# A change to a kernel

A Trainium2 kernel in raw Bass. Each change is traced through the code before it is run; then its result is given, and at the end why.

## The inputs

From the reference program:

~~~python
kernel_name = 'mk_conv_attn_hybrid_d4_conv_nchw1024_r4_e5d30c'
~~~

The reference program's inputs, by name, type and shape:

~~~text
x: float32 [8, 256, 16, 16]
L0_conv_theta_w: float32 [128, 256]
L0_conv_theta_b: float32 [128]
L0_conv_phi_w: float32 [128, 256]
L0_conv_phi_b: float32 [128]
L0_conv_g_w: float32 [128, 256]
L0_conv_g_b: float32 [128]
L0_conv_wz_w: float32 [256, 128]
L0_conv_wz_b: float32 [256]
L0_conv_bn_gamma: float32 [256]
L0_conv_bn_beta: float32 [256]
L1_conv_w1: float32 [64, 256, 1, 1]
L1_conv_peg_w: float32 [64, 1, 3, 3]
L1_conv_peg_b: float32 [64]
L1_conv_w2: float32 [64, 64, 3, 3]
L1_conv_w3: float32 [256, 64, 1, 1]
L1_conv_bn1_g: float32 [64]
L1_conv_bn1_b: float32 [64]
L1_conv_bn1_m: float32 [64]
L1_conv_bn1_v: float32 [64]
L1_conv_bn2_g: float32 [64]
L1_conv_bn2_b: float32 [64]
L1_conv_bn2_m: float32 [64]
L1_conv_bn2_v: float32 [64]
L1_conv_bn3_g: float32 [256]
L1_conv_bn3_b: float32 [256]
L1_conv_bn3_m: float32 [256]
L1_conv_bn3_v: float32 [256]
L2_attn_w_in: float32 [256, 768]
L2_attn_b_in: float32 [768]
L2_attn_w_out: float32 [256, 256]
L2_attn_b_out: float32 [256]
L2_ffn_weight: float32 [256, 256]
L3_attn_w_q: float32 [256, 256]
L3_attn_w_k: float32 [256, 256]
L3_attn_w_v: float32 [256, 256]
L3_attn_w_o: float32 [256, 256]
L3_ffn_We: float32 [8, 256, 256]
L3_ffn_be: float32 [8, 256]
L3_ffn_Wr: float32 [8, 256]
L3_ffn_br: float32 [8]
L3_ffn_Wo: float32 [256, 256]
L3_ffn_bo: float32 [256]
~~~

## The kernel

This version passes the check below. Parts that the changes do not touch are left out, as marked.

~~~python
from contextlib import ExitStack
import concourse.bass as bass
from concourse import mybir
F32 = mybir.dt.float32
BF16 = mybir.dt.bfloat16
I32 = mybir.dt.int32
ALU = mybir.AluOpType
ACT = mybir.ActivationFunctionType
AX = mybir.AxisListType
P = 128
BATCH, CH, IMG = 8, 256, 16
PIX = IMG * IMG
TOK = BATCH * PIX
NC2 = CH // P
INTER = 128
POOLED = PIX // 4
QUART = TOK // 4
WID = 64
PAD = IMG + 2
HEADS, DH = 16, 16
GROUPS = 4
EXPERTS = 8
SLOT = 32
QMAX = 2.0 ** 15 - 1.0
MIN_ABS = 1e-12
# ... lines 26 to 28 left out
EPS = 1e-5
MASKED = -1e30
QUARTERS = (2, 0, 3, 1)
def columns(*fields):
    at, out = 0, {}
    for name, width in fields:
        out[name] = (at, width)
        at += width
    return out, at
FIX, FIX_N = columns(("ident", P), ("ones", P), ("stack", P), ("tie", 2 * EXPERTS),
                     ("low_half", 1), ("half_sign", 1), ("half_shift", 1), ("minus_half", 2))
FIXB, FIXB_N = columns(("ident", P), ("tri0", 4 * P), ("tri1", 2 * P))
# ... lines 41 to 44 left out
                   ("g3", 2), ("b3", 2), ("m3", 2), ("v3", 2))
QUANT = W1["peg_b"][0]
WT, WT_N = columns(("in0", NC2 * 3 * CH), ("out0", NC2 * CH), ("in1", NC2 * 3 * CH), ("out1", NC2 * CH),
                   ("tern", NC2 * CH), ("bv0", CH), ("bo0", CH), ("bq0", NC2), ("bk0", NC2))
WM, WM_N = columns(("We", NC2 * EXPERTS * CH), ("Wr", NC2 * EXPERTS), ("Wo", NC2 * CH), ("be", CH), ("bo", NC2),
                   ("br", 2 * EXPERTS))
UNITS = 3 * GROUPS
RING = 6
OUT_LEAD = 0
BODY = 12
PT_RING = 9
STACKS = 3
LAG = 6
PARTS_OF_MAX = 2
Q_PARTS = (0, 0, 1, 1, 0, 2)
K_PARTS = (0, 1, 0, 1, 2, 0)
STACK = DH * len(Q_PARTS)
MAX_ROWS = PARTS_OF_MAX * HEADS // GROUPS
MAX_AT, BIAS_AT = STACK, STACK + MAX_ROWS
BIAS_ROWS = 6
def attention():
    out = [("S", u, u) for u in range(UNITS)]
    out += [("MS", g, 3 * g + 2) for g in range(GROUPS)]
    out += [("M", g, 3 * g + 4) for g in range(GROUPS)]
    out += [("X", u, u + LAG) for u in range(UNITS)]
    for g in range(GROUPS):
        last = 3 * (g | 1) + LAG
        out += [("O0", g, last + 4), ("O1", g, last + 4), ("OX", g, last + 6)]
    return out
LONG = ("V", "PR", "FF", "E")
FLOW = {
    0: (("LNa", 0, 0, -21), ("LNb", 0, 0, -19), ("XB", 0, 0, -17), ("T", 0, 0, -18), ("Q", 0, 0, -16),
        ("SPLIT", 0, 0, -15), ("K", 0, 0, -15), ("SPLIT", 0, 1, -14), ("V", 0, 0, -14), ("LOAD", 0, 0, -12),
        ("LOAD", 0, 1, -11), ("AT", 0, 0, 22), ("PR", 0, 0, 23), ("LNa", 1, 0, 24), ("LNb", 1, 0, 25),
        ("T", 1, 0, 27), ("FF", 1, 0, 29)),
    2: (("LNa", 2, 0, -21), ("LNb", 2, 0, -19), ("T", 2, 0, -18), ("Q", 2, 0, -16),
        ("SPLIT", 2, 0, -15), ("K", 2, 0, -15), ("SPLIT", 2, 1, -14), ("V", 2, 0, -14), ("LOAD", 2, 0, -12),
        ("LOAD", 2, 1, -11), ("AT", 2, 0, 22), ("PR", 2, 0, 23),
        ("LNa", 3, 0, 24), ("LNb", 3, 0, 25), ("T", 3, 0, 26), ("R", 3, 0, 27), ("RT", 3, 0, 27),
        ("RT", 3, 1, 28), ("RT", 3, 2, 29), ("RT", 3, 3, 30), ("GT", 3, 0, 31),
        ("GB", 3, 0, 32), ("E", 3, 0, 35), ("E", 3, 1, 36), ("E", 3, 2, 37), ("E", 3, 3, 38), ("E", 3, 4, 39),
        ("E", 3, 5, 40), ("E", 3, 6, 41), ("E", 3, 7, 42), ("CT", 3, 0, 44)),
}
AHEAD = {1: 6, 2: 12}
NORM_AHEAD = {1: {"LNa": 9, "LNb": 10}, 2: {"LNa": 15, "LNb": 16}}
BODIES = [(0, b) for b in range(BATCH)] + [(2, b) for b in range(BATCH)]
def body(stage, batch):
    return BODIES.index((stage - stage % 2, batch))
def in_order(engines):
    out = []
    for at, (s, b) in enumerate(BODIES):
        for k, (kind, n, step) in enumerate(attention()):
            if engines == "tensor":
                group = 0.5 if kind in ("O0", "O1") else 0
            else:
                group = 0 if kind in ("S", "MS", "M") else 2
            out.append(((BODY * at + step, group, 0, -at, k), (kind, s, b, n)))
        for k, (kind, stage, n, step) in enumerate(FLOW[s] + ((("PAD", 0, 0, -18),) if at == 0 else ())):
            if step < 0:
                step -= NORM_AHEAD.get(at, {}).get(kind, AHEAD.get(at, 0))
            place = (step, 1) if engines == "tensor" else (step + 1, 1) if kind in LONG else (step, 2)
            out.append(((BODY * at + place[0], place[1], 1, -at, k), (kind, stage, b, n)))
    return [piece for _, piece in sorted(out)]
JOBS = ("S", "M", "X", "OX", "T", "Q", "K", "V", "AT", "PR", "FF", "R", "GT", "GB", "E", "CT")
SETTLED = {"LNa": 2, "MS": 1, "OX": 1, "R": 1, "RT": 3, "E": 1}
def settled(piece):
    return SETTLED.get(piece[0], 0) + (piece[0] == "RT" and piece[3] == 3)
def signals(piece, bank):
    kind, n = piece[0], piece[3]
    out = []
    if kind in JOBS:
        out += [(f"bank_full{bank}", 1), (f"bank_drained{bank}", 1)]
    if kind == "O1":
        out += [(f"bank_full{6 + n % 2}", 1), (f"bank_drained{6 + n % 2}", 1)]
    if kind in SETTLED:
        out.append(("dve_step", settled(piece)))
    out += {"LNa": [("var_ready", 1), ("rstd_ready", 1)], "LNb": [("xn_ready", 1)], "XB": [("x_biased", 1)],
            "MS": [("max_split", 1)], "PAD": [("own_rows", 1), ("padded", 4), ("chosen", 1), ("chosen_spread", 16 * (STACKS - 1))], "CT": [("out_stored", 16)],
            "Q": [("first_ready0", 1)], "K": [("first_ready1", 1)],
            "SPLIT": [(f"second_ready{n}", 1), (f"third_ready{n}", 1), (f"parts_stored{n}", 16)],
            "LOAD": [(f"stack_loaded{n}", 16 * (len(Q_PARTS) + (piece[1] == 0 and n == 0)))],
            "R": [("router_shifted", 1)], "RT": {0: [("router_exp", 1)], 3: [("gates_ready", 1)]}.get(n, [])}.get(kind, [])
    return out
class Counts:
    def __init__(self):
        self.bank, self.after, self.total = {}, {}, {}
        jobs = 0
        for p in in_order("tensor"):
            if p[0] in JOBS:
                self.bank[p] = jobs % RING
                jobs += 1
            self.add(p, [(name, k) for name, k in signals(p, self.bank.get(p)) if name.startswith("bank")])
        for p in in_order("others"):
            self.add(p, [(name, k) for name, k in signals(p, self.bank.get(p)) if not name.startswith("bank")])
    def add(self, piece, signalled):
        for name, k in signalled:
            self.total[name] = self.total.get(name, 0) + k
            self.after[piece, name] = self.total[name]
COUNTS = Counts()
def build(nc, x_in, fix_in, fixb_in, bias_in, w0_in, w1_in, wt_in, wm_in, parts_dram, out):
    ctx = ExitStack()
    with ctx:
        def sb(name, shape, dt=F32, c=ctx):
            return c.enter_context(nc.sbuf_tensor(name, shape, dt))
        def sem(name):
            return ctx.enter_context(nc.semaphore(name))
        ps = ctx.enter_context(nc.psum_tensor("ps", [P, 8, 512], F32))
        fix = sb("fix", [P, FIX_N])
        fixb = sb("fixb", [P, FIXB_N], BF16)
        wt = sb("wt", [P, WT_N])
        wm = sb("wm", [P, WM_N])
        X = sb("X", [P, 2 * BATCH, CH])
        def F(name, lo=0, n=None):
            at, w = FIX[name]
            return fix[:, at + lo:at + lo + (w - lo if n is None else n)]
        def FB(name, lo=0, n=None):
            at, w = FIXB[name]
            return fixb[:, at + lo:at + lo + (w - lo if n is None else n)]
        def T(name, lo=0, n=None):
            at, w = WT[name]
            return wt[:, at + lo:at + lo + (w - lo if n is None else n)]
        def M(name, lo=0, n=None):
            at, w = WM[name]
            return wm[:, at + lo:at + lo + (w - lo if n is None else n)]
        fix_loaded = sem("fix_loaded")
        fixb_loaded = sem("fixb_loaded")
# ... lines 171 to 180 left out
        with ExitStack() as c1:
            def eb(name, shape, dt=F32):
                return sb(name, shape, dt, c1)
# ... lines 184 to 209 left out
            dwq = eb("dwq", [P, 9, P], BF16)
            hp1 = eb("hp1", [P, BATCH, PAD, PAD], BF16)
            hp2 = eb("hp2", [P, BATCH, PAD, PAD], BF16)
            hq3 = eb("hq3", [P, TOK], BF16)
            hi = ys[:, :].bitcast(BF16)
# ... lines 215 to 224 left out
            TURN_BANK = (2, 3, 4, 6, 7, 0, 6, 3)
            FOLD_BANK = (5, 2, 0, 1, 2, 4, 5, 6)
            BE_TURN_BANK, BE_FOLD_BANK = 4, 5
            def expert(e):
                return M("We").rearrange("p (c n) -> p c n", c=NC2)[:, :, e * CH:(e + 1) * CH]
            def A0(name, lo_=0, n=None):
                a_, w_ = W0[name]
                return w0[:, a_ + lo_:a_ + lo_ + (w_ - lo_ if n is None else n)]
            def A1(name, lo_=0, n=None):
                a_, w_ = W1[name]
                return w1[:, a_ + lo_:a_ + lo_ + (w_ - lo_ if n is None else n)]
            cols = iter(range(112))
            def col(n=1):
                c = [next(cols) for _ in range(n)]
                return small[:, c[0]:c[0] + n]
# ... lines 240 to 301 left out
            @block.sync
            def _(sp):
                sp.dma_start(w0[:], w0_in).then_inc(w0_loaded, 16)
                for q in range(4):
                    for c in range(NC2):
                        sp.dma_start(
                            xc[:, c, q * QUART:(q + 1) * QUART].rearrange("p (b n) -> p b n", b=2),
                            x_in[2 * q:2 * q + 2, c * P:(c + 1) * P, :].rearrange("b p n -> p b n"),
                        ).then_inc(x_loaded[q], 16)
                sp.dma_start(fix[:], fix_in).then_inc(fix_loaded, 16)
                sp.dma_start(w1[:], w1_in).then_inc(w1_loaded, 16)
                sp.dma_start(fixb[:], fixb_in.bitcast(BF16)).then_inc(fixb_loaded, 16)
                sp.dma_start(wm[:], wm_in).then_inc(wm_loaded, 16)
                sp.dma_start(wt[:], wt_in).then_inc(wt_loaded, 16)
            @block.gpsimd
            def _(pool):
# ... lines 318 to 324 left out
                def z_deviation(o):
                    pool.wait_ge(z_var, o + 1)
                    pool.tensor_tensor(z_rstd[:, o:o + 1], z_ve[:, o:o + 1], F("minus_half", 0, 1), ALU.pow)\
                        .then_inc(z_pow, 1)
                def add_x(o, n):
                    q = QUARTERS[n]
                    pool.wait_ge(z_scaled, 4 * o + n + 1)
                    x_ = x1[:, o, q * QUART:(q + 1) * QUART]
                    pool.tensor_tensor(x_, x_, xc[:, o, q * QUART:(q + 1) * QUART], ALU.add).then_inc(x1_by_pool, 1)
# ... lines 334 to 340 left out
            def _(pe):
                def turn_expert(e):
                    for hh in range(NC2):
                        for c in range(NC2):
                            mm = pe.transpose(ps[:, TURN_BANK[e], hh * CH + c * P:hh * CH + (c + 1) * P],
                                              expert(e)[:, c, hh * P:(hh + 1) * P], F("ident"))
                    mm.then_inc(fold_turned, 1)
                def fold_expert(e):
                    pe.wait_ge(fold_turned_out, e + 1)
                    for c in range(NC2):
                        for hh in range(NC2):
                            mm = pe.matmul(ps[:, FOLD_BANK[e], c * CH:(c + 1) * CH],
                                           turned_we[e % 3][:, hh * CH + c * P:hh * CH + (c + 1) * P],
                                           M("Wo", hh * CH, CH), start=(hh == 0), stop=(hh == 1))
                    mm.then_inc(fold_done, 1)
# ... lines 356 to 416 left out
                def all_max(k, ready):
                    pe.wait_ge(max_ready, ready)
                    pe.matmul(ps[:, 7, 0:P], gmax[k].broadcast_to([P, P]), F("ident"), start=True, stop=True)\
                      .then_inc(max_rows, 1)
# ... lines 421 to 458 left out
                pe.wait_ge(folded, 9)
                for k, (src, wgt) in enumerate(((hp1, dwq), (hp2, w2q))):
                    for q in range(4):
                        pe.wait_ge(parts_ready, 4 + 4 * k + q + 1)
# ... lines 463 to 484 left out
            def _(act):
                def expert_turned(e):
                    act.wait_ge(fold_turned, e + 1)
                    act.activation(turned_we[e % 3], ps[:, TURN_BANK[e], :], ACT.Copy).then_inc(fold_turned_out, 1)
                def expert_folded(e):
                    act.wait_ge(fold_done, e + 1)
                    act.activation(expert(e), ps[:, FOLD_BANK[e], :].rearrange("p (c n) -> p c n", c=NC2),
                                   ACT.Copy).then_inc(folded, 1)
# ... lines 493 to 517 left out
                def z_to_sbuf(o, q):
                    act.wait_ge(z_done, 4 * o + q + 1)
                    act.activation(z[:, o, q * QUART:(q + 1) * QUART], ps[:, (6 + 4 * o + q) % 8, :], ACT.Identity,
                                   bias=A0("wz_b", o, 1)).then_inc(z_out, 1)
                def scale_z(o, n):
                    sl = slice(QUARTERS[n] * QUART, (QUARTERS[n] + 1) * QUART)
                    act.wait_ge(z_affine, o + 1)
                    act.activation(x1[:, o, sl], z[:, o, sl], ACT.Identity, scale=z_a[:, o:o + 1],
                                   bias=z_b[:, o:o + 1]).then_inc(z_scaled, 1)
# ... lines 527 to 549 left out
                for q in range(4):
                    sl = slice(q * QUART, (q + 1) * QUART)
                    act.activation(r256[:, :, sl], x1[:, :, sl], ACT.Copy, bias=ROUND_256, scale=isc[0]).then_inc(rounded, 1)
                    act.activation(r1[:, :, sl], x1[:, :, sl], ACT.Copy, bias=ROUND_1, scale=isc[0]).then_inc(rounded, 1)
# ... lines 554 to 558 left out
                for k in range(1, 4):
                    act.wait_ge(scale_ready, k + 1)
                    for q in range(4):
                        sl = slice(q * QUART, (q + 1) * QUART)
                        src = ps[:, q, :] if k == 1 else h[:, sl]
                        act.activation(n256[:, sl], src, ACT.Copy, bias=ROUND_256, scale=fac[k]).then_inc(rounded, 1)
                        act.activation(n1[:, sl], src, ACT.Copy, bias=ROUND_1, scale=facn[k]).then_inc(rounded, 1)
                    if k < 3:
                        for q in range(4):
                            sl = slice(q * QUART, (q + 1) * QUART)
                            act.wait_ge(conv_done, 4 * k + q + 1)
                            act.activation(h[:, sl], ps[:, 4 * (2 - k) + q, :], ACT.Relu, bias=bnb[k - 1],
                                           scale=aff_a[k - 1]).then_inc(relu_out, 1)
                for q in range(4):
                    sl = slice(q * QUART, (q + 1) * QUART)
                    for o in range(NC2):
                        act.wait_ge(res_added, 2 * q + o + 1)
# ... lines 576 to 581 left out
            def _(dve):
                steps = [0]
                def settle(ins):
                    steps[0] += 1
                    ins.then_inc(dve_done, 1)
                    dve.wait_ge(dve_done, steps[0])
# ... lines 588 to 611 left out
                def quantised(name, dst):
                    a_, n_ = W1[name]
                    m_, s_ = qbits[:, a_:a_ + n_], qsign[:, a_:a_ + n_]
                    return dve.tensor_tensor(dst, m_, s_, ALU.mult)
# ... lines 616 to 629 left out
                for tap in range(9):
                    op = dve.tensor_scalar(dwq[:, tap, :], F("stack"), pegq[:, tap:tap + 1], None, ALU.mult)
                op.then_inc(wq_ready, 1)
                dve.wait_ge(turned, 1)
                dve.tensor_copy(at[:, 0:2, :].rearrange("p a n -> p (a n)"), ps[:, 0, :]).then_inc(turned_out_dve, 1)
                for k, v_ in enumerate(("v1", "v2", "v3")):
                    dve.tensor_scalar(inv_ve[k], A1(v_), EPS, None, ALU.add).then_inc(bn_ve, 1)
                dve.wait_ge(bn_pow, 3)
# ... lines 638 to 659 left out
                def stats_of(o, quarters):
                    for q in quarters:
                        dve.wait_ge(z_out, 4 * o + q + 1)
                        op = dve.bn_stats(zst[:, o, q, :], z[:, o, q * QUART:(q + 1) * QUART])
                    return op
                def variance(o):
                    settle(dve.bn_aggr(zmv[:, o, :], zst[:, o].rearrange("p a n -> p (a n)")))
                    dve.tensor_scalar(z_ve[:, o:o + 1], zmv[:, o, 1:2], EPS, None, ALU.add).then_inc(z_var, 1)
                def affine_z(o):
                    c = slice(o, o + 1)
                    dve.wait_ge(z_pow, o + 1)
                    settle(dve.tensor_tensor(z_a[:, c], z_rstd[:, c], A0("gamma", o, 1), ALU.mult))
                    settle(dve.tensor_tensor(z_t[:, c], z_a[:, c], zmv[:, o, 0:1], ALU.mult))
                    dve.tensor_tensor(z_b[:, c], A0("beta", o, 1), z_t[:, c], ALU.subtract).then_inc(z_affine, 1)
                def add_x(o, n):
                    q = QUARTERS[n]
                    dve.wait_ge(z_scaled, 4 * o + n + 1)
                    x_ = x1[:, o, q * QUART:(q + 1) * QUART]
                    settle(dve.tensor_tensor(x_, x_, xc[:, o, q * QUART:(q + 1) * QUART], ALU.add))
                def max_x(o, n):
                    q = QUARTERS[n]
                    if n % 2 == 0:
                        dve.wait_ge(x1_by_pool, 2 * o + n // 2 + 1)
                    return dve.tensor_reduce(maxes[0][:, 4 * o + n:4 * o + n + 1], x1[:, o, q * QUART:(q + 1) * QUART],
                                             AX.X, ALU.max, apply_absolute_value=True)
# ... lines 685 to 701 left out
                def scale_of(k, n, acc_scale=None):
                    dve.wait_ge(max_rows, k + 1)
                    settle(dve.tensor_reduce(top[k], ps[:, 7, 0:P], AX.X, ALU.max))
                    if acc_scale is not None:
                        settle(dve.tensor_tensor(scl[k], top[k], acc_scale, ALU.mult))
                        settle(dve.tensor_scalar(scl[k], scl[k], MIN_ABS, 1.0 / QMAX, ALU.max, ALU.mult))
                    else:
                        settle(dve.tensor_scalar(scl[k], top[k], MIN_ABS, 1.0 / QMAX, ALU.max, ALU.mult))
                    settle(dve.reciprocal(isc[k], scl[k]))
                    if acc_scale is not None:
                        settle(dve.tensor_tensor(fac[k], isc[k], acc_scale, ALU.mult))
                    dve.tensor_tensor(facn[k], fac[k], F("low_half"), ALU.mult).then_inc(scale_ready, 1)
                def affine_of(k):
                    if k == 3:
                        settle(dve.tensor_scalar(aff_a[2], inv_g[2], scl[k], None, ALU.mult))
                    else:
                        settle(dve.tensor_tensor(aff_a[k - 1], inv_g[k - 1], scl[k], ALU.mult))
# ... lines 719 to 723 left out
                for q in range(4):
                    sl = slice(q * QUART, (q + 1) * QUART)
                    dve.wait_ge(rounded, 2 * q + 1)
                    settle(dve.tensor_scalar(hi3[:, :, sl], r256[:, :, sl], ROUND_256, None, ALU.subtract))
# ... lines 728 to 731 left out
                for k in range(1, 4):
                    for q in range(4):
                        sl = slice(q * QUART, (q + 1) * QUART)
                        if k == 1:
                            dve.wait_ge(conv_done, q + 1)
# ... lines 737 to 746 left out
                    for q in range(4):
                        sl = slice(q * QUART, (q + 1) * QUART)
                        dve.wait_ge(rounded, 8 * k + 2 * q + 1)
                        settle(dve.tensor_scalar(n256[:, sl], n256[:, sl], F("half_sign"), F("half_shift"),
# ... lines 751 to 759 left out
                for q in range(4):
                    sl = slice(q * QUART, (q + 1) * QUART)
                    for o in range(NC2):
                        n = 2 * q + o
# ... lines 764 to 770 left out
        with ExitStack() as c2:
            def lb(name, shape, dt=F32):
                return sb(name, shape, dt, c2)
# ... lines 774 to 786 left out
            QS = lb("QS", [P, STACKS, HEADS, PIX], BF16)
            KS = lb("KS", [P, STACKS, HEADS, PIX], BF16)
            V = lb("V", [P, STACKS, 2, HEADS, SLOT])
            nmax = lb("nmax", [P, 2, GROUPS, 2, 4])
            nparts = lb("nparts", [P, 2, 2, P], BF16)
            PT = lb("PT", [P, PT_RING, 512])
            OT = lb("OT", [P, 2, PIX])
            chosen = lb("chosen", [P, HEADS // GROUPS], BF16)
            oinv = lb("oinv", [P, 2, 2, 4])
            attn = lb("attn", [P, 2, CH])
# ... lines 797 to 807 left out
            asked = {}
            def wait(eng, name, piece, less=0):
                value = COUNTS.after.get((piece, name)) if piece else None
                if value is not None and value - less > asked.get((id(eng), name), 0):
                    asked[id(eng), name] = value - less
                    eng.wait_ge(sems[name], value - less)
            def bank_number(piece):
                if piece is None:
                    return None
                return 6 + piece[3] % 2 if piece[0] == "O1" else COUNTS.bank.get(piece)
            def full(eng, piece):
                wait(eng, f"bank_full{bank_number(piece)}", piece)
            def drained(eng, piece, less=0):
                wait(eng, f"bank_drained{bank_number(piece)}", piece, less)
            def bank(piece):
                return ps[:, COUNTS.bank[piece], :]
            def drain(piece):
                return sems[f"bank_drained{COUNTS.bank[piece]}"]
            def flat(ap):
                return ap.rearrange("p a n -> p (a n)")
            def which(stage):
                return stage % 2
            def normT(stage, batch):
                return xnT3[:, batch % 2] if stage == 3 else xnT[:, which(stage)]
            def before(piece, by=1):
                return piece[0], piece[1], piece[2] - by, piece[3]
            def previous(kind, stage, batch, n, by=1):
                at = body(stage, batch) - by
                if at < 0:
                    return None
                s, b = BODIES[at]
                return kind, s + stage % 2, b, n
            def stack(stage, batch):
                return body(stage, batch) % STACKS
            def earlier_unit(kind, stage, batch, n, by, per):
                return previous(kind, stage, batch, (n - by) % per, (by - n + per - 1) // per)
            def pt_slot(piece, unit):
                return (UNITS * body(*piece[1:3]) + unit) % PT_RING
            def rows_of(stage):
                return slice(0, BIAS_AT + (BIAS_ROWS if stage == 0 else 0))
            def sync_piece(sp, piece):
                kind, stage, batch, n = piece
                if kind == "SPLIT":
                    wait(sp, f"stack_loaded{n}", previous("LOAD", stage, batch, n))
                    wait(sp, f"third_ready{n}", piece)
                    sp.dma_start(parts_dram[n].rearrange("r (c p) n -> p (r c) n", p=P),
                                 parts[:, n].rearrange("p r c n -> p (r c) n"))\
                        .then_inc(sems[f"parts_stored{n}"], 16)
                if kind == "LOAD":
                    full(sp, previous("X", stage, batch, UNITS - 1, STACKS))
                    wait(sp, f"parts_stored{n}", ("SPLIT", stage, batch, n))
                    for c, r in enumerate((Q_PARTS, K_PARTS)[n]):
                        sp.dma_start((QS, KS)[n][DH * c:DH * (c + 1), stack(stage, batch)]
                                     .rearrange("d (o h) n -> d o (h n)", o=NC2),
                                     parts_dram[n, r].rearrange("(o d h) n -> d o (h n)", o=NC2, d=DH))\
                            .then_inc(sems[f"stack_loaded{n}"], 16)
                    if stage == 0 and n == 0:
                        zeros = fixb_in[P - 1:P, FIXB["tri0"][0]:FIXB["tri0"][0] + 4 * P].bitcast(BF16)
                        sp.dma_start(QS[MAX_AT:MAX_AT + MAX_ROWS, stack(stage, batch)].rearrange("p (a h) n -> p a (h n)", h=2),
                                     zeros.unsqueeze(1).broadcast_to([MAX_ROWS, HEADS // 2, 4 * P]))\
                            .then_inc(sems[f"stack_loaded{n}"], 16)
                if kind == "PAD":
                    wait(sp, "chosen", piece)
                    for k in range(1, STACKS):
                        sp.dma_start(KS[MAX_AT:MAX_AT + MAX_ROWS, k], KS[MAX_AT:MAX_AT + MAX_ROWS, 0])\
                            .then_inc(sems["chosen_spread"], 16)
                if kind == "CT":
                    wait(sp, "out_stored", before(piece))
                    drained(sp, piece)
                    sp.dma_start(out[OUT_LEAD + batch:OUT_LEAD + batch + 1, :, :].rearrange("b (c p) n -> p (b c) n", p=P),
                                 res[:, batch % 2]).then_inc(sems["out_stored"], 16)
            def pool_piece(pool, piece):
                kind, stage, batch, n = piece
                if kind == "LNa":
                    wait(pool, "var_ready", piece)
                    pool.tensor_tensor(rstd[:, which(stage)], ve[:, which(stage)], F("minus_half"), ALU.pow)\
                        .then_inc(sems["rstd_ready"], 1)
                if kind == "XB":
                    wait(pool, "xn_ready", ("LNb", stage, batch, 0))
                    x_ = X[:, 2 * batch:2 * batch + 2, :]
                    pool.tensor_tensor(x_, x_, T("bo0").unsqueeze(1).broadcast_to([P, 2, CH]), ALU.add)\
                        .then_inc(sems["x_biased"], 1)
                if kind == "SPLIT" and (stage, batch) != (0, 0):
                    split(pool, piece)
            def split(eng, piece):
                kind, stage, batch, n = piece
                drained(eng, ("QK"[n], stage, batch, 0))
                second, third = (parts[:, n, r] for r in (1, 2))
                by_row = "p c (m n) -> p (c m) n"
                wait(eng, f"parts_stored{n}", previous(*piece))
                if (stage, batch) == (0, 0):
                    eng.tensor_copy(second, rest[:, n]).then_inc(sems[f"second_ready{n}"], 1)
                else:
                    eng.tensor_tensor(second.rearrange(by_row, n=P), rest[:, n].rearrange(by_row, n=P),
                                      F("ones").unsqueeze(1).broadcast_to([P, NC2 * 2, P]), ALU.mult)\
                       .then_inc(sems[f"second_ready{n}"], 1)
                wait(eng, f"second_ready{n}", piece)
                eng.tensor_tensor(third, rest[:, n], second, ALU.subtract).then_inc(sems[f"third_ready{n}"], 1)
            def tensor_piece(pe, piece):
                kind, stage, batch, n = piece
                par, at = batch % 2, stack(stage, batch)
                if kind in JOBS:
                    drained(pe, piece, 1)
                    d = bank(piece)
                mm = None
                def turn4(src):
                    for c in range(NC2):
                        for t in range(2):
                            mm = pe.transpose(d[:, c * PIX + t * P:c * PIX + (t + 1) * P],
                                              src[:, t, c * P:(c + 1) * P], F("ident"))
                    return mm
                def rows(w, src):
                    for o in range(NC2):
                        for c in range(NC2):
                            mm = pe.matmul(d[:, o * PIX:(o + 1) * PIX], w[:, c, o], src[:, c, :],
                                           start=(c == 0), stop=(c == 1))
                    return mm
                def toks(w, wstep, w_at, src, width=CH):
                    for t in range(2):
                        for c in range(NC2):
                            mm = pe.matmul(d[:, t * width:(t + 1) * width], src[:, c, t * P:(t + 1) * P],
                                           w[:, c * wstep + w_at:c * wstep + w_at + width],
                                           start=(c == 0), stop=(c == 1))
                    return mm
                if kind == "T":
                    wait(pe, "xn_ready", ("LNb", stage, batch, 0))
                    mm = turn4(xn[:, which(stage)])
                if kind in ("Q", "K", "V"):
                    drained(pe, ("T", stage, batch, 0))
                    if piece in (("Q", 0, 0, 0), ("Q", 2, 0, 0)):
                        pe.wait_ge(turned_by_dim, 4 if stage == 0 else 8)
                    w = T("in0" if stage == 0 else "in1")
                    if kind == "V":
                        mm = toks(w, 3 * CH, 2 * CH, normT(stage, batch))
                    else:
                        mm = rows(by_dim[:, stage // 2, "QK".index(kind)], normT(stage, batch))
                if kind == "S":
                    if n == 0:
                        if piece == ("S", *BODIES[0], 0):
                            pe.wait_ge(fixb_loaded, 16)
                            pe.wait_ge(bias_loaded, 32 * STACKS)
                        first_body = ("PAD", *BODIES[0], 0)
                        wait(pe, "padded", first_body)
                        wait(pe, "chosen", first_body)
                        if stack(stage, batch):
                            wait(pe, "chosen_spread", first_body)
                        for k in range(2):
                            wait(pe, f"stack_loaded{k}", ("LOAD", stage, batch, k))
                    g, part = n // 3, n % 3
                    r = rows_of(0) if stage == 0 else slice(0, STACK)
                    if part == 0:
                        pe.matmul(d, FB("ident"), FB("tri0"), start=True, stop=False, skip_group_check=True)
                        for j in range(4):
                            mm = pe.matmul(d[:, j * P:(j + 1) * P], QS[r, at, 4 * g + j, 0:P], KS[r, at, 4 * g + j, 0:P],
                                           start=False, stop=(j == 3), skip_group_check=True)
                    else:
                        pe.matmul(d.rearrange("p (j k n) -> p j k n", j=2, k=2)[:, :, 1, :], FB("ident"),
                                  FB("tri1").rearrange("p (j n) -> p j n", j=2), start=True, stop=False,
                                  skip_group_check=True)
                        for jj in range(2):
                            h = 4 * g + 2 * (part - 1) + jj
                            mm = pe.matmul(d[:, jj * PIX:(jj + 1) * PIX], QS[r, at, h, P:2 * P], KS[r, at, h, :],
                                           start=False, stop=(jj == 1), skip_group_check=True)
                if kind == "M":
                    wait(pe, "max_split", ("MS", *piece[1:]))
                    for t in range(2):
                        mm = pe.matmul(d[:, t * P:(t + 1) * P], nparts[:, n % 2, t], FB("ident"),
                                       start=True, stop=True)
                if kind == "X":
                    g, part = n // 3, n % 3
                    r = rows_of(stage)
                    if part == 0:
                        drained(pe, ("M", stage, batch, g))
                    heads = (0, 1) if part == 0 else (2, 3) if part == 1 else (0, 1, 2, 3)
                    kt = part // 2
                    width = 512 // len(heads)
                    pe.matmul(d.rearrange("p (j n) -> p j n", n=width)[:, :, 0:P], FB("tri0", 0, P),
                              FB("ident").unsqueeze(1).broadcast_to([P, len(heads), P]), start=True, stop=False,
                              skip_group_check=True)
                    for k, j in enumerate(heads):
                        mm = pe.matmul(d[:, k * width:(k + 1) * width], KS[r, at, 4 * g + j, kt * P:(kt + 1) * P],
                                       QS[r, at, 4 * g + j, kt * P:], start=False, stop=(k == len(heads) - 1),
                                       skip_group_check=True)
                if kind == "O0":
                    o = ps[:, 6 + n % 2, :]
                    drained(pe, ("X", stage, batch, 3 * n))
                    drained(pe, ("X", stage, batch, 3 * n + 1))
                    if n == 0:
                        drained(pe, ("V", stage, batch, 0))
                    drained(pe, ("O1", stage, batch, n), 1)
                    for j in range(4):
                        pe.matmul(o[32 * j:32 * j + 32, 0:PIX], V[:, at, 0, 4 * n + j, :],
                                  PT[:, pt_slot(piece, 3 * n + j // 2), (j % 2) * PIX:(j % 2 + 1) * PIX],
# ... lines 1001 to 1027 left out
                if kind == "GT":
                    wait(pe, "gates_ready", ("RT", stage, batch, 3))
                    for t in range(2):
                        mm = pe.transpose(d[:, t * P:(t + 1) * P], gate[:, par, t, :], F("ident"))
# ... lines 1032 to 1047 left out
            def turn_by_dim(act, m):
                by_head = T(("in0", "in1")[m]).rearrange("p (c k o h d) -> p c k o h d", c=NC2, k=3, o=NC2, h=P // DH)
                for k, scale in enumerate((DH ** -0.5, 1.0)):
                    for o in range(NC2):
                        act.activation(by_dim[:, m, k, :, o].rearrange("p c (d h) -> p c d h", d=DH),
                                       by_head[:, :, k, o].rearrange("p c h d -> p c d h"),
                                       ACT.Copy, scale=scale).then_inc(turned_by_dim, 1)
            def scalar_piece(act, piece):
                kind, stage, batch, n = piece
                par = batch % 2
                def copy_out(dst):
                    act.activation(dst, bank(piece), ACT.Copy).then_inc(drain(piece), 1)
                if kind == "T":
                    full(act, piece)
                    full(act, {3: ("E", 3, batch - 2, 7), 1: ("FF", 1, batch - 1, 0)}.get(stage, ("V", stage, batch - 1, 0)))
                    copy_out(flat(normT(stage, batch)))
                if kind in ("Q", "K"):
                    k = "QK".index(kind)
                    full(act, piece)
                    wait(act, f"parts_stored{k}", previous("SPLIT", stage, batch, k))
                    if stage == 0:
                        bias = qk_bias[:, 0 if kind == "Q" else 1]
# ... lines 1070 to 1074 left out
                    op.then_inc(sems[f"first_ready{k}"], 1)
                if kind == "PAD":
                    wait(act, "own_rows", piece)
                    one_per_row = chosen[MAX_AT:MAX_AT + MAX_ROWS, :].unsqueeze(1).unsqueeze(3)
                    act.activation(KS[MAX_AT:MAX_AT + MAX_ROWS, 0].rearrange("p (g h) n -> p g h n", g=GROUPS),
                                   one_per_row.broadcast_to([MAX_ROWS, GROUPS, HEADS // GROUPS, PIX]), ACT.Copy)\
                       .then_inc(sems["chosen"], 1)
                if piece == ("XB", 0, 1, 0):
                    turn_by_dim(act, 1)
                if kind == "M":
                    full(act, piece)
                    act.activation(QS[MAX_AT:MAX_AT + MAX_ROWS, stack(stage, batch), 4 * n:4 * n + 4, :],
                                   bank(piece)[MAX_AT:MAX_AT + MAX_ROWS, 0:PIX].unsqueeze(1)
                                   .broadcast_to([MAX_ROWS, 4, PIX]), ACT.Copy).then_inc(drain(piece), 1)
# ... lines 1089 to 1097 left out
                if kind == "AT":
                    full(act, piece)
                    full(act, ("PR", stage, batch - 1, 0))
                    copy_out(flat(attnT))
                if kind == "RT" and n == 0:
                    wait(act, "router_shifted", ("R", stage, batch, 0))
                    act.activation(lg[:, 5], lg[:, 1], ACT.Exp).then_inc(sems["router_exp"], 1)
                if kind == "GT":
                    full(act, piece)
# ... lines 1107 to 1114 left out
            def pt_free(eng, piece):
                earlier = earlier_unit("X", *piece[1:], PT_RING, UNITS)
                if earlier:
                    full(eng, ("O1", *earlier[1:3], earlier[3] // 3))
            def vector_piece(dve, piece):
# ... lines 1120 to 1122 left out
                def settle(ins):
                    local[0] += 1
                    ins.then_inc(sems["dve_step"], 1)
                    wait(dve, "dve_step", piece, settled(piece) - local[0])
                def rows_of_x():
                    return xt[:, par] if stage == 3 else X[:, 2 * batch:2 * batch + 2, :]
# ... lines 1129 to 1149 left out
                if kind in ("Q", "K"):
                    k = "QK".index(kind)
                    wait(dve, f"first_ready{k}", piece)
                    wait(dve, f"third_ready{k}", previous("SPLIT", stage, batch, k))
                    if stage == 0:
                        bias = qk_bias[:, 0 if kind == "Q" else 1]
# ... lines 1156 to 1161 left out
                if kind == "SPLIT" and (stage, batch) == (0, 0):
                    split(dve, piece)
                if kind == "PAD":
                    dve.wait_ge(fixb_loaded, 16)
                    rows = slice(MAX_AT, MAX_AT + MAX_ROWS)
                    half = MAX_ROWS // PARTS_OF_MAX
                    dve.tensor_tensor(chosen[rows, :], FB("ident", MAX_AT, half)[rows, :],
# ... lines 1169 to 1171 left out
                    pads = V[:].rearrange("p a t h s -> p (a t h) s")
                    dve.memset(pads[:, :, DH + 1:], 0.0).then_inc(sems["padded"], 1)
                    dve.memset(pads[:, :, DH:DH + 1], 1.0).then_inc(sems["padded"], 1)
                if kind == "V":
                    full(dve, piece)
                    full(dve, previous("O1", stage, batch, GROUPS - 1, STACKS))
                    for t in range(2):
                        dst = V[:, stack(stage, batch), t, :, 0:DH]
                        src = bank(piece)[:, t * CH:(t + 1) * CH].rearrange("p (h d) -> p h d", d=DH)
                        if stage == 0:
                            op = dve.tensor_tensor(dst, src, T("bv0").rearrange("p (h d) -> p h d", d=DH), ALU.add)
                        else:
                            op = dve.tensor_copy(dst, src)
# ... lines 1185 to 1193 left out
                if kind == "MS":
                    wait(dve, "padded", ("PAD", *BODIES[0], 0))
                    for part in range(3):
                        drained(dve, ("S", stage, batch, 3 * n + part))
                    full(dve, earlier_unit("M", stage, batch, n, 2, GROUPS))
                    first, second = (nparts[:, n % 2, :, MAX_AT + 4 * r:MAX_AT + 4 * r + 4] for r in range(PARTS_OF_MAX))
                    settle(dve.tensor_copy(first, nmax[:, par, n]))
                    dve.tensor_tensor(second, nmax[:, par, n], first, ALU.subtract).then_inc(sems["max_split"], 1)
                if kind == "OX":
                    full(dve, piece)
                    if n == 0:
                        full(dve, ("AT", stage, batch - 1, 0))
                    o4 = bank(piece)[:, 0:2 * P].rearrange("p (t j s) -> p t j s", t=2, j=4)
                    settle(dve.reciprocal(oinv[:, n % 2], o4[:, :, :, DH]))
                    dve.tensor_tensor(attn[:, :, 4 * DH * n:4 * DH * (n + 1)].rearrange("p t (j d) -> p t j d", j=4),
                                      o4[:, :, :, 0:DH], oinv[:, n % 2].unsqueeze(3).broadcast_to([P, 2, 4, DH]),
                                      ALU.mult).then_inc(drain(piece), 1)
                if kind in ("PR", "FF"):
# ... lines 1212 to 1221 left out
                def wide(v):
                    return v.unsqueeze(2).broadcast_to([P, 2, EXPERTS])
                def first_largest(D, one):
                    settle(dve.scalar_tensor_tensor(C, D, 0.0, F("tie").rearrange("p (t e) -> p t e", t=2),
                                                    ALU.is_equal, ALU.mult))
                    settle(dve.tensor_reduce(m, C, AX.X, ALU.max))
                    settle(dve.tensor_tensor(one, C, wide(m), ALU.is_equal))
                if kind == "R":
# ... lines 1230 to 1233 left out
                    settle(dve.tensor_reduce(l1[:, 0, :], L, AX.X, ALU.max))
                    dve.tensor_tensor(D, L, wide(l1[:, 0, :]), ALU.subtract).then_inc(sems["router_shifted"], 1)
                if kind == "RT" and n == 0:
                    wait(dve, "router_shifted", ("R", stage, batch, 0))
                    first_largest(D, one)
                if kind == "RT" and n == 1:
                    settle(dve.scalar_tensor_tensor(L, one, MASKED, D, ALU.mult, ALU.add))
                    settle(dve.tensor_reduce(m, L, AX.X, ALU.max))
                    settle(dve.tensor_tensor(L, L, wide(m), ALU.subtract))
                if kind == "RT" and n == 2:
                    first_largest(L, two)
                if kind == "RT" and n == 3:
                    wait(dve, "router_exp", ("RT", stage, batch, 0))
                    settle(dve.tensor_tensor(one, one, two, ALU.add))
                    settle(dve.tensor_reduce(su, E, AX.X, ALU.add))
                    settle(dve.reciprocal(m, su))
                    settle(dve.tensor_tensor(one, one, E, ALU.mult))
                    dve.tensor_tensor(gate[:, par, :, 0:EXPERTS], one, wide(m), ALU.mult).then_inc(sems["gates_ready"], 1)
                if kind == "GB":
                    full(dve, piece)
                    full(dve, ("CT", stage, batch - 1, 0))
                    dve.tensor_tensor(flat(acc), bank(piece), flat(xt[:, par]), ALU.add).then_inc(drain(piece), 1)
                if kind == "E":
                    t, e = n // 4, n % 4
                    wait(dve, "gates_ready", ("RT", stage, batch, 3))
                    if e == 0:
                        drained(dve, ("GB", stage, batch, 0))
# ... lines 1261 to 1270 left out
            with nc.Block() as block:
                @block.sync
                def _(sp):
                    for k, stacks in enumerate((QS, KS)):
                        for par in range(STACKS):
                            sp.dma_start(stacks[BIAS_AT:BIAS_AT + BIAS_ROWS, par], bias_in[:, k].bitcast(BF16))\
                              .then_inc(bias_loaded, 16)
                    for piece in in_order("others"):
                        sync_piece(sp, piece)
                    sp.wait_ge(sems["out_stored"], COUNTS.total["out_stored"])
                @block.gpsimd
                def _(pool):
                    for piece in in_order("others"):
                        pool_piece(pool, piece)
                @block.tensor
                def _(pe):
                    pe.wait_ge(prepared, 1)
                    both = WT["bq0"][0]
                    pe.matmul(ps[:, 7, 0:2 * NC2], ident_by_dim[:], wt[:, both:both + 2 * NC2], start=True, stop=True)\
                      .then_inc(bias_turned, 1)
                    for piece in in_order("tensor"):
                        tensor_piece(pe, piece)
                @block.scalar
                def _(act):
                    act.wait_ge(wt_loaded, 16)
                    turn_by_dim(act, 0)
                    act.wait_ge(prepared, 3)
                    for piece in in_order("others"):
                        scalar_piece(act, piece)
                @block.vector
                def _(dve):
                    dve.wait_ge(wt_loaded, 16)
                    dve.tensor_copy(ident_by_dim[:].rearrange("p (d h) -> p d h", d=DH),
                                    F("ident").rearrange("p (h d) -> p d h", d=DH)).then_inc(prepared, 1)
                    dve.wait_ge(bias_turned, 1)
                    dve.tensor_scalar(qk_bias[:, 0], ps[:, 7, 0:NC2], DH ** -0.5, None, ALU.mult).then_inc(prepared, 1)
                    dve.tensor_copy(qk_bias[:, 1], ps[:, 7, NC2:2 * NC2]).then_inc(prepared, 1)
                    dve.wait_ge(prepared, 3)
                    for piece in in_order("others"):
                        vector_piece(dve, piece)
def bf16_bits(np, v):
    u = np.ascontiguousarray(v, np.float32).view(np.uint32)
    return ((u + 0x7FFF + (u >> 16 & 1)) >> 16).astype(np.uint16)
def _fixed(np):
    fix = np.zeros((P, FIX_N), np.float32)
    def put(name, v):
        a, n = FIX[name]
        fix[:, a:a + n] = v
# ... lines 1319 to 1321 left out
    lower = (r >= WID)[:, None]
    put("stack", (r[:, None] % WID) == (r[None, :] % WID))
    put("tie", np.tile(EXPERTS - np.arange(EXPERTS), 2)[None, :])
    put("low_half", lower)
# ... lines 1326 to 1329 left out
    def putb(name, v):
        a, n = FIXB[name]
        fb[:v.shape[0], a:a + n] = v
    tri = np.where(r[None, :] <= r[:, None], 0.0, MASKED)
    putb("ident", np.eye(P))
    putb("tri0", np.tile(tri, (1, 4)))
    putb("tri1", np.tile(tri, (1, 2)))
    def parts(v):
        out, v = [], np.asarray(v, np.float32)
        for _ in range(3):
            h = (bf16_bits(np, v).astype(np.uint32) << 16).view(np.float32)
            out.append(h)
            v = v - h
        return np.stack(out)
    first = 2.0 ** -(2.0 ** -(np.log2(HEADS) - 3))
    slopes = np.asarray([first * first ** h for h in range(HEADS)], np.float32)[:, None]
    where = np.arange(PIX, dtype=np.float32)[None, :]
    all_ = (3, HEADS, PIX)
    bias = np.zeros((BIAS_ROWS, 2, HEADS, PIX), np.float32)
    bias[:3, 0], bias[3:, 0] = np.ones(all_), np.broadcast_to(-where, all_)
    bias[:3, 1], bias[3:, 1] = parts(slopes * where), parts(np.broadcast_to(slopes, all_[1:]))
    return fix, bf16_bits(np, fb), bf16_bits(np, bias)
def kernel(**inputs):
# ... lines 1353 to 1358 left out
    def chunks(w):
        return w.reshape(-1, P, w.shape[1]).transpose(1, 0, 2).reshape(P, -1)
    def cols(vec):
        return vec.reshape(-1, P).T
    def twice(a):
        return np.concatenate([a, a], 0)
    def pack(layout, total, **parts):
        buf = np.zeros((P, total), f32)
        for name, a in parts.items():
            at, n = layout[name]
            buf[:, at:at + n] = a
        return buf
# ... lines 1371 to 1391 left out
    be = np.zeros((P, CH), f32)
    be[:EXPERTS] = v["L3_ffn_be"]
    wm = pack(WM, WM_N, We=chunks(v["L3_ffn_We"].transpose(2, 0, 1).reshape(CH, EXPERTS * CH)),
              Wr=chunks(v["L3_ffn_Wr"].T), Wo=chunks(v["L3_ffn_Wo"].T), be=be, bo=cols(v["L3_ffn_bo"]),
              br=np.tile(v["L3_ffn_br"], 2)[None, :])
# ... lines 1397 to 1401 left out
    args = [nc.dram_tensor(n, a.shape, _mybir.dt.from_np(a.dtype), kind="ExternalInput").ap() for n, a in arrays.items()]
    parts_dram = nc.dram_tensor("parts_dram", (2, 3, CH, PIX), _mybir.dt.bfloat16, kind="Internal").ap()
    out = nc.dram_tensor("out_dram", (OUT_LEAD + BATCH, CH, PIX), _mybir.dt.float32, kind="ExternalOutput").ap()
    build(nc, *args, parts_dram, out)
    r = _run(nc, [arrays], core_ids=[0])
    return r.results[0]["out_dram"][OUT_LEAD:].reshape(BATCH, CH, IMG, IMG)
~~~

## The check

Each version is built for the chip and then run in the instruction-level simulator with its race detector on. The run must end, and the outputs must be finite and agree with the reference within bounds. A version can fail by a data race, a semaphore race, a deadlock, NaN or inf, wrong values, a read of memory that it has not written, or a refusal by the build. The simulator fills memory that was never written with NaN and refuses most reads of bytes that still belong to an earlier tile. The race detector takes semaphore waits and drains, with what follows from them, as order. Queue order serves between TensorE's matmuls and transposes, except in the row-tile case below; on another engine it does not order a compute instruction's write after an earlier compute instruction's read, whatever the distance. It also counts as data races, when nothing orders them, two engines on one PSUM bank and 32-partition quadrant, reads included; two matmuls from different row tiles of one tiling mode into one bank and quadrant; and two Pool instructions in which different Q7 cores both read or both write the same 16 partitions, the cores being counted from each operand's start partition. A wait on an engine's compute instruction covers its earlier compute instructions. Most reads of SBUF or PSUM bytes last written under another tensor's name are refused, padding included.

## Change 1, to the kernel above

~~~diff
--- before.py
+++ after.py
@@ -86,6 +86,7 @@
         ("E", 3, 5, 40), ("E", 3, 6, 41), ("E", 3, 7, 42), ("CT", 3, 0, 44)),
 }
 AHEAD = {1: 6, 2: 12}
+FIRST = (("PAD", 0, 0, -18), ("LATE", 0, 0, -10), ("LATE", 0, 1, -10))
 NORM_AHEAD = {1: {"LNa": 9, "LNb": 10}, 2: {"LNa": 15, "LNb": 16}}
 BODIES = [(0, b) for b in range(BATCH)] + [(2, b) for b in range(BATCH)]
 def body(stage, batch):
@@ -99,7 +100,7 @@
             else:
                 group = 0 if kind in ("S", "MS", "M") else 2
             out.append(((BODY * at + step, group, 0, -at, k), (kind, s, b, n)))
-        for k, (kind, stage, n, step) in enumerate(FLOW[s] + ((("PAD", 0, 0, -18),) if at == 0 else ())):
+        for k, (kind, stage, n, step) in enumerate(FLOW[s] + (FIRST if at == 0 else ())):
             if step < 0:
                 step -= NORM_AHEAD.get(at, {}).get(kind, AHEAD.get(at, 0))
             place = (step, 1) if engines == "tensor" else (step + 1, 1) if kind in LONG else (step, 2)
@@ -123,7 +124,7 @@
             "Q": [("first_ready0", 1)], "K": [("first_ready1", 1)],
             "SPLIT": [(f"second_ready{n}", 1), (f"third_ready{n}", 1), (f"parts_stored{n}", 16)],
             "LOAD": [(f"stack_loaded{n}", 16 * (len(Q_PARTS) + (piece[1] == 0 and n == 0)))],
-            "R": [("router_shifted", 1)], "RT": {0: [("router_exp", 1)], 3: [("gates_ready", 1)]}.get(n, [])}.get(kind, [])
+            "LATE": [("late_loaded", 16 * len(Q_PARTS))], "R": [("router_shifted", 1)], "RT": {0: [("router_exp", 1)], 3: [("gates_ready", 1)]}.get(n, [])}.get(kind, [])
     return out
 class Counts:
     def __init__(self):
@@ -849,6 +850,7 @@
                 kind, stage, batch, n = piece
                 if kind == "SPLIT":
                     wait(sp, f"stack_loaded{n}", previous("LOAD", stage, batch, n))
+                    wait(sp, "late_loaded", previous("LATE", stage, batch, n))
                     wait(sp, f"third_ready{n}", piece)
                     sp.dma_start(parts_dram[n].rearrange("r (c p) n -> p (r c) n", p=P),
                                  parts[:, n].rearrange("p r c n -> p (r c) n"))\
@@ -856,16 +858,14 @@
                 if kind == "LOAD":
                     full(sp, previous("X", stage, batch, UNITS - 1, STACKS))
                     wait(sp, f"parts_stored{n}", ("SPLIT", stage, batch, n))
-                    for c, r in enumerate((Q_PARTS, K_PARTS)[n]):
-                        sp.dma_start((QS, KS)[n][DH * c:DH * (c + 1), stack(stage, batch)]
-                                     .rearrange("d (o h) n -> d o (h n)", o=NC2),
-                                     parts_dram[n, r].rearrange("(o d h) n -> d o (h n)", o=NC2, d=DH))\
-                            .then_inc(sems[f"stack_loaded{n}"], 16)
+                    loads(sp, piece, f"stack_loaded{n}", 0, NC2 if body(stage, batch) else 1)
                     if stage == 0 and n == 0:
                         zeros = fixb_in[P - 1:P, FIXB["tri0"][0]:FIXB["tri0"][0] + 4 * P].bitcast(BF16)
                         sp.dma_start(QS[MAX_AT:MAX_AT + MAX_ROWS, stack(stage, batch)].rearrange("p (a h) n -> p a (h n)", h=2),
                                      zeros.unsqueeze(1).broadcast_to([MAX_ROWS, HEADS // 2, 4 * P]))\
                             .then_inc(sems[f"stack_loaded{n}"], 16)
+                if kind == "LATE":
+                    loads(sp, piece, "late_loaded", 1, NC2)
                 if kind == "PAD":
                     wait(sp, "chosen", piece)
                     for k in range(1, STACKS):
@@ -876,6 +876,14 @@
                     drained(sp, piece)
                     sp.dma_start(out[OUT_LEAD + batch:OUT_LEAD + batch + 1, :, :].rearrange("b (c p) n -> p (b c) n", p=P),
                                  res[:, batch % 2]).then_inc(sems["out_stored"], 16)
+            def loads(sp, piece, name, first, last):
+                kind, stage, batch, n = piece
+                heads = slice(first * HEADS // NC2, last * HEADS // NC2)
+                for c, r in enumerate((Q_PARTS, K_PARTS)[n]):
+                    sp.dma_start((QS, KS)[n][DH * c:DH * (c + 1), stack(stage, batch), heads]
+                                 .rearrange("d (o h) n -> d o (h n)", o=last - first),
+                                 parts_dram[n, r].rearrange("(o d h) n -> d o (h n)", o=NC2, d=DH)[:, first:last])\
+                        .then_inc(sems[name], 16)
             def pool_piece(pool, piece):
                 kind, stage, batch, n = piece
                 if kind == "LNa":
@@ -953,6 +961,8 @@
                             wait(pe, "chosen_spread", first_body)
                         for k in range(2):
                             wait(pe, f"stack_loaded{k}", ("LOAD", stage, batch, k))
+                    if n == UNITS // 2:
+                        wait(pe, "late_loaded", previous("LATE", stage, batch, 1, 0))
                     g, part = n // 3, n % 3
                     r = rows_of(0) if stage == 0 else slice(0, STACK)
                     if part == 0:
~~~

### Trace

1. Hunks in order.
 - `FIRST` adds pieces `("LATE", 0, 0, -10)` and `("LATE", 0, 1, -10)` beside PAD. The `in_order` loop takes them for `at == 0` only.
 - `signals`: each LATE piece adds `16 * len(Q_PARTS)` = 96 to one semaphore, `late_loaded`.
 - `sync_piece` SPLIT: a new wait on `late_loaded`, guarding the store into `parts_dram[n]`.
 - `sync_piece` LOAD: body 0 loads only the first half of the heads of QS/KS. Other bodies load both halves. LATE loads the second half.
 - `loads`: new helper with slices of QS/KS and `parts_dram`.
 - `tensor_piece` S: a wait on `late_loaded` at `n == UNITS // 2`, which is 6.

2. Places in the order. LATE has kind not in LONG, so its "others" key is (-10, 2, 1, 0, k). LATE n=0 comes directly before LATE n=1, since only k differs. Body 0's LOADs stand at -12 and -11, both earlier. In the "tensor" order LATE is not in JOBS, so it takes no bank, and the bank numbering `jobs % RING` is unchanged. `signals` gives it no dve_step. Counts: `after[("LATE",0,0,0),"late_loaded"]` = 96, `after[("LATE",0,0,1),"late_loaded"]` = 192, total 192. The creation of `sems` is in left-out lines, so whether `late_loaded` is created there cannot be read. Its name enters `COUNTS.total` like every other.

3. Shapes in `loads`. Body 0, LOAD: first=0, last=1, so heads = slice(0, 8). The destination `[16, 8, 256]` becomes `[16, 1, 2048]`. The source `(o d h) n` with o=2, d=16, h=8 becomes `[16, 2, 2048]`, then `[:, 0:1]` gives `[16, 1, 2048]`. These agree. LATE: first=1, last=2, heads = slice(8, 16), source `[:, 1:2]`, equal shapes again. Bodies 1 to 15: first=0, last=2, heads = slice(0, 16), with the same access as before. The partition stays in dim 0 with a step of one row, and the last dim is contiguous. Each call issues 6 DMAs of 16 increments, which is 96 and matches `signals`. Body 0's LOAD n=0 still has 6 + 1 = 7 DMAs, 112. Shapes and counts hold.

4. Are the second-half bytes in place before they are read? S unit n uses g = n // 3 and heads 4g to 4g+3. Units 0 to 5 use heads 0 to 7, given by LOAD; unit 6 starts head 8. At `n == UNITS // 2` the piece is `previous("LATE", 0, 0, 1, 0)`: at = 0, giving `("LATE", 0, 0, 1)`, value 192. That is the total of both LATEs, so every one of the 12 DMAs has landed by then. X unit 6 stands at step 12, S unit 6 at step 6, and X follows on the same engine after the wait. For body 1 the lookup is `("LATE", 0, 1, 1)`, absent from `after`, so there is no wait and none is needed, as body 1 loads 16 heads by LOAD. This reader is closed by the wait for the full 192.

5. Does LATE read a complete `parts_dram`? The sync engine waited for `parts_stored0` = 16 in LOAD n=0 and for `parts_stored1` = 16 in LOAD n=1. Both precede LATE on that engine, so the stores have landed. Rows written by LATE are 0 to 95 of stack 0, heads 8 to 15. The zeros, M rows and PAD rows start at MAX_AT = 96, and the bias rows at 104. There is no overlap. Body 3, the next user of stack 0, waits for the last X of body 0 before its LOAD, and that X follows the wait for 192.

6. Next reader to guard: the store of body 1 overwrites `parts_dram[n]`, which LATE n reads. Position of SPLIT n=0 in body 1: -15 - 6 = -21, plus 12 = -9. SPLIT n=1: -14 - 6 + 12 = -8. Both come after both LATE pieces at -10. The sync queue therefore runs as follows:
 - LATE 0: 6 DMAs into `late_loaded`, reading `parts_dram[0, r]`
 - LATE 1: 6 DMAs into `late_loaded`, reading `parts_dram[1, r]`
 - SPLIT body 1 n=0: wait `stack_loaded0` ≥ 112, wait `late_loaded` ≥ 96, wait `third_ready0` ≥ 2, store to `parts_dram[0]`
 - SPLIT body 1 n=1: wait `late_loaded` ≥ 192, store to `parts_dram[1]`

7. Is the 96 met only by LATE 0? When the sync engine arrives at that wait, 192 increments are already issued, and no wait stands between LATE 0 and LATE 1 on it (the LATE branch is just `loads(...)`). The Trainium skill's DMA page says that completion is not FIFO per issuing engine, and that two DMAs in flight on one semaphore can fill each other's count. So five LATE 0 DMAs plus one LATE 1 DMA can make 96, or a mixture of engine increments can. The value 96 does not identify LATE 0.

8. Could another edge order it anyway? `stack_loaded0` ≥ 112 covers LOAD 0, not LATE. `third_ready0` for body 1 comes from Pool's `split`, which waits for the drained Q bank, `parts_stored0` and `second_ready0`; none follows LATE. The Q bank is drained by work on ScalarE and VectorE behind `first_ready` and `parts_stored`, also without LATE in the printed waits. The only other printed waiter on `late_loaded` is the PE's 192 at S unit 6, step 6. The sync store at -9 depends on nothing after that unit. Nothing closes the mixture.

9. Comparison with the neighbouring counters, to see whether an intermediate wait of this kind is usual here. `stack_loaded{n}` is one semaphore per n, and SPLIT of body b waits for LOAD of body b-1 before LOAD b is issued, so each value belongs to one set. `chosen_spread` is waited at its total of 32. `x_loaded[q]` is split per quarter. Only `late_loaded` is shared by two unordered sets and waited at half its total.

10. The consequence in data: if 96 is reached early, the store of body 1 overwrites `parts_dram[0]` while a LATE 0 DMA may still be reading it. That data race comes from the same gap. For n=1 the wait of 192 is the total, so that store is ordered.

11. Deadlock check. LATE waits for nothing. SPLIT body 1 waits for DMAs already issued, and PE's wait for 192 depends on DMAs issued at -10 without dependence on S. No cycle appears.

12. Weighing: shapes, counts, PE coverage and stack reuse hold. The one fault is the `late_loaded` ≥ 96 wait with 192 in flight, which stands on every schedule since the sync order is fixed. It is a wait that different increments can meet. The unordered write of `parts_dram[0]` against LATE 0's reads follows from it and ranks second. The forecast is that the version fails with a semaphore race on `late_loaded`.

Verdict before the run: it fails with a semaphore race (chance of passing: 6 in 100).

### Result

The version failed with a semaphore race.

~~~text
SemaphoreRace: SP (I-986) waits for semaphore $193 late_loaded >= 96, which can be met by SP (I-972) (incremented it to 16), SP (I-973) (incremented it to 32), SP (I-974) (incremented it to 48), SP (I-975) (incremented it to 64), SP (I-976) (incremented it to 80), SP (I-977) (incremented it to 96) and also by SP (I-978) (incremented it to 112), SP (I-979) (incremented it to 128), SP (I-980) (incremented it to 144), SP (I-981) (incremented it to 160), SP (I-982) (incremented it to 176), SP (I-983) (incremented it to 192): on hardware the wait may pass after either.
~~~

## Trying a fix

Step 7 already found this fault. SP (I-986) waits for `late_loaded` >= 96, meant for I-972 to I-977, yet I-978 to I-983 are in flight on $193. The SPLIT wait must ask for 192, the total, as the PE does.

~~~diff
--- before.py
+++ after.py
@@ -851,5 +851,5 @@
                 if kind == "SPLIT":
                     wait(sp, f"stack_loaded{n}", previous("LOAD", stage, batch, n))
-                    wait(sp, "late_loaded", previous("LATE", stage, batch, n))
+                    wait(sp, "late_loaded", previous("LATE", stage, batch, 1))
                     wait(sp, f"third_ready{n}", piece)
                     sp.dma_start(parts_dram[n].rearrange("r (c p) n -> p (r c) n", p=P),
~~~

SPLIT n=0 of body 1 now waits for 192, which only all 12 LATE DMAs together can reach, so its store follows every read of `parts_dram[0]`. SPLIT n=1 finds 192 already asked for on SP and stays covered. Both LATE pieces stand at -10, before the SPLIT at -9, and wait for nothing, so no deadlock arises. No semaphore or byte of memory is added. What remains is a fault the message hid, perhaps in left-out lines. Chance of passing: 92 in 100.

The patched version passed the check.

The pass confirms that asking for 192 removes the semaphore race; the patched version was not run on a chip. The patch cures the fault but adds more order than needed: the store into `parts_dram[0]` now also waits for `LATE` 1, which reads only `parts_dram[1]`, so that overlap is given up. One semaphore per n, as `stack_loaded{n}` has, would keep it.

## Why change 1 failed

The rule comes from the message and from the Trainium skill's DMA page: DMAs in flight on one semaphore can fill each other's count, so a partial count names no set.

Before the change, all heads came by `LOAD` on `stack_loaded{n}`, one semaphore per n, and `SPLIT` waited for the previous body's set before the next `LOAD` was issued.

A chip would be exposed too. An early pass lets body 1's store overwrite `parts_dram[0]` while `LATE` 0 may still read it, giving wrong Q rows for heads 8 to 15. The damage itself was not run.

The trace in hindsight. The forecast before the first run was right. Step 7 decided it, on the order and counts of step 6.

Step 8 is false in "The only other printed waiter on `late_loaded` is the PE's 192": SP also waits for 192 at `SPLIT` n=1 of body 1, as step 6 lists. The finding stands, since that wait comes after the endangered store.

The data race of step 10 was named in no message; the patched version does not have it, because the full count covers all six reads of `LATE` 0. Step 2 left the creation of `sems` open in unprinted lines; the message's `late_loaded` shows that it was created. Step 8's account of the Q bank's drain rests partly on left-out lines.

To carry over. When a change puts two groups of DMAs on one semaphore, check whether any wait asks for less than everything that may have been issued by then. If so, and nothing orders the second group after that wait or after the first group's completion, the partial count does not name the first group, whatever the issue order.
